# A change to a kernel

A Trainium2 kernel in Tile for eight cores. Each change is traced through the code before it is run; then its result is given, and at the end why.

## The inputs

From the reference program:

~~~python
kernel_name = 'mk_hybrid_d1_jaxref_r8_e5d653'
~~~

The reference program's inputs, by name, type and shape, before any split over the cores:

~~~text
L0_attn_a_x: bfloat16 [4, 1024, 128]
L0_attn_a_qkv_w: bfloat16 [384, 128]
L0_attn_a_qkv_b: bfloat16 [384]
L0_attn_a_out_w: bfloat16 [128, 128]
L0_attn_a_out_b: bfloat16 [128]
L0_attn_b_Wq_down: bfloat16 [128, 1024]
L0_attn_b_Wk_down: bfloat16 [128, 1024]
L0_attn_b_Wv_down: bfloat16 [128, 1024]
L0_attn_b_Wq_up_c: bfloat16 [64, 4]
L0_attn_b_Wq_up_e: bfloat16 [64, 4]
L0_attn_b_Wk_up_c: bfloat16 [64, 4]
L0_attn_b_Wk_up_e: bfloat16 [64, 4]
L0_attn_b_Wv_up: bfloat16 [64, 8]
L0_attn_b_Wc: bfloat16 [128, 128]
L0_ffn_W_exp: bfloat16 [128, 512]
L0_ffn_b_exp: bfloat16 [512]
L0_ffn_up_weights: bfloat16 [9, 256, 2, 2]
L0_ffn_up_bias: bfloat16 [512]
L0_ffn_down_weights: bfloat16 [9, 256, 2, 2]
L0_ffn_W_con: bfloat16 [512, 128]
L0_ffn_b_con: bfloat16 [128]
L0_ffn_down_bias: bfloat16 [128]
~~~

## The kernel

This version passes the check below. Parts that the changes do not touch are left out, as marked.

~~~python
import math
import ml_dtypes
import numpy as np
from concourse import bass, mybir
from concourse.libnrt import (
    TRN2_NUM_CORES_PER_NODE,
    PhysicalAddress,
    get_dma_mask_from_physical,
    logical_to_physical_core_id,
)
from concourse.kernels.custom_comms.operand import DstId, remote_transfer
F32 = mybir.dt.float32
BF = mybir.dt.bfloat16
ALU = mybir.AluOpType
ACTF = mybir.ActivationFunctionType
NODE = TRN2_NUM_CORES_PER_NODE
BF_NP = ml_dtypes.bfloat16
NBS = (3, 2)
CHUNKS = [[0, 1], [2], [3]]
PACE = 0.6
OFFSET = 60.0
ALL8 = ("core_a", "core_b", "hbm")
def input_shard_spec():
    return {
        "L0_attn_b_Wq_down": (None, ALL8),
        "L0_attn_b_Wk_down": (None, ALL8),
        "L0_attn_b_Wv_down": (None, ALL8),
        "L0_ffn_W_exp": (ALL8, None),
        "L0_ffn_W_con": (None, ALL8),
    }
def _bf(a):
    return np.ascontiguousarray(np.asarray(a, dtype=np.float32).astype(BF_NP))
def _consts():
    c = {}
    ident = np.eye(128)
    sel = np.zeros((128, 4, 4, 32))
    sels = np.zeros((128, 4, 4, 32))
    for h in range(16):
        for d in range(8):
            sel[h * 8 + d, h // 4, h % 4, d] = 1
            sels[h * 8 + d, h // 4, h % 4, 8] = 1
    c["sel"] = _bf(np.concatenate([ident, sels.reshape(128, 512), sel.reshape(128, 512)], 1))
    tab = np.zeros((2, 128, 1536))
    dtab = np.zeros((2, 128, 17, 64))
    trig = np.zeros((2, 8, 2, 1024), dtype=np.float32)
    inv = (1.0 / np.float32(10000.0) ** (np.arange(0, 4, 2, dtype=np.float32) / np.float32(4))).astype(np.float32)
    fr = (np.arange(1024, dtype=np.float32)[:, None] * inv[None, :]).astype(np.float32)
    emb = np.concatenate([fr, fr], -1)
    cos, sin = np.cos(emb), np.sin(emb)
    for cc in range(2):
        t = np.arange(8)[:, None]
        r = np.arange(64)[None, :]
        own = (128 * t + 64 * cc + r).reshape(-1)
        oth = (128 * t + 64 * (1 - cc) + r).reshape(-1)
        allt = np.concatenate([own, oth])
        for j in range(4):
            b = 32 * j
            tab[cc, b + 16, :512] = own - own % 64
            tab[cc, b + 17, :512] = own % 64
            tab[cc, b + 18 : b + 21, :512] = 1
            tab[cc, b + 8, 512:] = -1
            tab[cc, b + 16 : b + 18, 512:] = -1
            tab[cc, b + 18, 512:] = allt - allt % 64
            tab[cc, b + 19, 512:] = allt % 64
            tab[cc, b + 20, 512:] = -OFFSET
        trig[cc, :4, 0, :] = 1
        trig[cc, 4:, 0, :] = cos[allt].T
        trig[cc, 4:, 1, :] = sin[allt].T
        kj = np.concatenate([64 * cc + np.arange(64), 64 * (1 - cc) + np.arange(64)])
        qi = 64 * cc + np.arange(64)
        d = kj[:, None] - qi[None, :]
        for h in range(16):
            dtab[cc, :, h, :] = np.exp(-(0.5 ** h) * np.abs(d))
        dtab[cc, :, 16, :] = np.where(d <= 0, 3.0e38, 0.0)
    c["tab"] = _bf(tab.reshape(256, 1536))
    c["trig"] = np.ascontiguousarray(trig.reshape(16, 2048))
    c["dtab"] = _bf(dtab.reshape(256, 17 * 64))
    cols = np.zeros((128, 8), dtype=np.float32)
    cols[:, 0:2] = 1
    cols[:, 4:8] = 1
    for p in range(128):
        if 16 <= p % 32 <= 19:
            cols[p, 0:2] = -1, 0
            for g in range(4):
                cols[p, 4 + g] = 0.5 ** (4 * g + p // 32)
        if p % 32 == 8:
            cols[p, 2] = -1
        if p % 32 == 20:
            cols[p, 2] = -OFFSET
            cols[p, 3] = 1
    c["cols"] = cols
    a = np.zeros((64, 7, 2, 128))
    for s in range(7):
        st = 2 ** s
        for p in range(128):
            m = (p // (2 * st)) * st + p % st
            a[m, s, (p // st) % 2, p] = 1
    c["bsel"] = _bf(a.reshape(64, 7 * 256))
    d = np.arange(1920)[None, :] - 896 - np.arange(128)[:, None]
    c["far"] = np.abs(d).astype(np.float32)
    c["later"] = _bf(np.where(d <= 0, 0.0, -1e30))
    return c
def _phys(logical, node):
    return logical_to_physical_core_id(logical, node, trn_type="TRN2")
def _send(tc, cc, arm, dst_rank, *pairs):
    lg = arm.logical % NODE
    node = arm.node_id_4 & 1
    pd = _phys(lg - lg % 8 + dst_rank, node)
    mask = get_dma_mask_from_physical(arm.pa.phys, pd)
    pa = PhysicalAddress.from_phys(pd)
    for src, dst in pairs:
        cc.remote_dma_fused(
            [
                remote_transfer(
                    dst_ids=[DstId(rid=pa.rid, pnc=pa.pnc)],
                    dma_engine_mask=mask,
                    remote_sem=cc.sems[0].sem,
                    src=src,
                    dst=dst,
                )
            ]
        )
    return bin(mask).count("1") * len(pairs)
def kernel(tc, ins, outs):
    nc = tc.nc
    C = _consts()
    dram = {k: nc.inline_tensor(v, name="c_" + k) for k, v in C.items()}
    G8 = [list(range(8))]
    v, sc, pe, gp = nc.vector, nc.scalar, nc.tensor, nc.gpsimd
    from collections import deque
    from contextlib import ExitStack
    es = ExitStack()
    with es:
        cp = es.enter_context(tc.sbuf_pool(name="const", bufs=1))
        wk = es.enter_context(tc.sbuf_pool(name="work", bufs=2))
        w1 = es.enter_context(tc.sbuf_pool(name="single", bufs=1))
        psS = [es.enter_context(tc.psum_pool(name="psS%d" % i, bufs=1)) for i in range(2)]
        psA = es.enter_context(tc.psum_pool(name="psA", bufs=1))
        psM = es.enter_context(tc.psum_pool(name="psM", bufs=2))
        def ct(name, shape, dt=BF):
            return cp.tile(shape, dt, name=name)
        def misc(dt=F32):
            return psM.tile([128, 512 if dt == F32 else 1024], dt, name="misc", tag="misc")
        def big(i):
            return psS[i].tile([128, NBS[i], 512], F32, name="S%d" % i, tag="S")
        x = ins["L0_attn_a_x"]
        pid_s = nc.sync.partition_id()
        pid_a = sc.partition_id()
        X = ct("X", [128, 2, 4, 128])
        xv = x[:, :, :].rearrange("b (T a c r) d -> b c a r T d", T=4, a=2, c=2, r=64)
        sel = ct("sel", [128, 1152])
        qkvw = ct("qkvw", [128, 3, 128])
        nc.sync.dma_start(out=qkvw[:], in_=ins["L0_attn_a_qkv_w"][:, :].rearrange("(i p) d -> p i d", p=128))
        sc.dma_start(out=sel[:, 0:640], in_=dram["sel"][:, 0:640])
        for s_, eng, pid in ((0, nc.sync, pid_s), (1, sc, pid_a)):
            cidx = pid % 2 if s_ == 0 else 1 - pid % 2
            for a in range(2):
                src = xv[bass.ds(pid // 2, 1), bass.ds(cidx, 1), a].rearrange("o u r T d -> (o u r) T d")
                eng.dma_start(out=X[64 * a : 64 * a + 64, s_], in_=src)
        pc = pid_s % 2
        ident = sel[:, 0:128]
        selsg = lambda g: sel[:, 128 + 128 * g : 256 + 128 * g]
        selg = lambda g: sel[:, 640 + 128 * g : 768 + 128 * g]
        brow = ct("brow", [1, 384])
        sc.dma_start(out=brow[:], in_=ins["L0_attn_a_qkv_b"][:].unsqueeze(0))
        cols = ct("cols", [128, 8], F32)
        sc.dma_start(out=cols[:], in_=dram["cols"][:, :])
        tab = ct("tab", [128, 1536])
        nc.sync.dma_start(out=tab[:], in_=dram["tab"][:, :].rearrange("(c p) f -> c p f", c=2)[bass.ds(pc, 1)].rearrange("o p f -> (o p) f"))
        dtab = ct("dtab", [128, 17, 64])
        nc.sync.dma_start(
            out=dtab[:],
            in_=dram["dtab"][:, :].rearrange("(c p) (h q) -> c p h q", c=2, h=17)[bass.ds(pc, 1)].rearrange("o p h q -> (o p) h q"),
        )
        bw = ct("bw", [64, 2, 7, 4, 4])
        bw2 = ct("bw2", [128, 2, 2, 2, 4])
        for i, n in enumerate(("L0_ffn_up_weights", "L0_ffn_down_weights")):
            w = ins[n][:, :, :, :]
            nc.sync.dma_start(out=bw[:, i], in_=w[0:7].rearrange("s (c m) i j -> m s c (i j)", m=64))
            nc.sync.dma_start(out=bw2[:, i], in_=w[7:9].rearrange("s (c m) i j -> m s c (i j)", m=128))
        bsel = ct("bsel", [64, 7, 2, 128])
        nc.sync.dma_start(out=bsel[:], in_=dram["bsel"][:, :].rearrange("p (s b q) -> p s b q", s=7, b=2))
        outw = ct("outw", [128, 128])
        rows = ct("rows", [1, 3, 128])
        wdn = ct("wdn", [128, 3, 128])
        for i, n in enumerate("qkv"):
            nc.sync.dma_start(out=wdn[:, i, :], in_=ins["L0_attn_b_W%s_down" % n][:, :])
        wexp = ct("wexp", [17, 512])
        nc.sync.dma_start(out=wexp[0:16, :], in_=ins["L0_ffn_W_exp"][:, :])
        nc.sync.dma_start(out=wexp[16:17, :], in_=ins["L0_ffn_b_exp"][:].unsqueeze(0))
        wcon = ct("wcon", [128, 4, 16])
        nc.sync.dma_start(out=wcon[:], in_=ins["L0_ffn_W_con"][:, :].rearrange("(c p) d -> p c d", p=128))
        ups = ct("ups", [128, 24])
        for half in range(2):
            for i, (n, w) in enumerate((("Wq_up_c", 4), ("Wq_up_e", 4), ("Wk_up_c", 4), ("Wk_up_e", 4), ("Wv_up", 8))):
                nc.sync.dma_start(out=ups[64 * half : 64 * half + 64, 4 * i : 4 * i + w], in_=ins["L0_attn_b_" + n][:, :])
        nc.sync.dma_start(out=outw[:], in_=ins["L0_attn_a_out_w"][:, :])
        for i, n in enumerate(("L0_attn_a_out_b", "L0_ffn_b_con", "L0_ffn_down_bias")):
            nc.sync.dma_start(out=rows[:, i, :], in_=ins[n][:].unsqueeze(0))
        upr = ct("upr", [4, 128])
        nc.sync.dma_start(out=upr[:], in_=ins["L0_ffn_up_bias"][:].rearrange("(c p) -> c p", p=128))
        nc.sync.dma_start(out=sel[:, 640:1152], in_=dram["sel"][:, 640:1152])
        wc = ct("wc", [128, 128])
        nc.sync.dma_start(out=wc[:], in_=ins["L0_attn_b_Wc"][:, :])
        trig = ct("trig", [128, 2, 1024], F32)
        tsrc = dram["trig"][:, :].rearrange("(c p) f -> c p f", c=2)
        for h in range(16):
            nc.sync.dma_start(out=trig[8 * h : 8 * h + 8], in_=tsrc[bass.ds(pc, 1)].rearrange("o p (k t) -> (o p) k t", k=2))
        fin = nc.dram_tensor("fin", [4, 8, 128, 128], BF)
        for t in range(4):
            nc.sync.dma_start(out=fin[t].rearrange("r p d -> p r d"), in_=sel[:, 0:1024].rearrange("p (r d) -> p r d", d=128))
        nhalf = ct("nhalf", [128, 8], F32)
        gp.memset(nhalf[:], -0.5)
        ones = ct("ones", [1, 128])
        gp.memset(ones[:], 1.0)
        warm = ct("warm", [128, 1], F32)
        v.memset(warm[:], 0.0)
        sc.activation(warm[:], warm[:], ACTF.Exp)
        WE = ct("WE", [128, 2, 16, 32])
        v.memset(WE[:], 0.0)
        brc = ct("brc", [1, 640])
# ... lines 222 to 232 left out
        def ln_stats(src, n, tag):
            st = wk.tile([128, n, 6], F32, name="st" + tag)
            mv = wk.tile([128, n, 2], F32, name="mv" + tag)
            ve = wk.tile([128, n], F32, name="ve" + tag)
            rs = wk.tile([128, n], F32, name="rs" + tag)
            for i in range(n):
                v.bn_stats(st[:, i, :], src[i])
            for i in range(n):
                v.bn_aggr(mv[:, i, :], st[:, i, :])
            v.tensor_scalar(ve[:], mv[:, :, 1], 1e-5, None, ALU.add)
            gp.tensor_tensor(rs[:], ve[:], nhalf[:, 0:n], op=ALU.pow)
            return mv, rs
        def gen_layernorm(src, n, dst, tag):
            mv, rs = ln_stats([src[:, i, :] for i in range(n)], n, tag)
            yield
            for i in range(n):
                v.tensor_scalar(dst[:, i, :], src[:, i, :], mv[:, i, 0:1], rs[:, i : i + 1], ALU.subtract, ALU.mult)
        def to_feature_major(src, n, dst):
            ps = misc(BF)
            for i in range(n):
                pe.transpose(ps[:, i * 128 : (i + 1) * 128], src[:, i, :], ident)
            v.tensor_copy(dst, ps[:, 0 : n * 128])
# ... lines 255 to 274 left out
        Z = ct("Z", [128, 2, 4, 2, 64])
        qc = ct("qc", [128, 512])
        prod = ct("prod", [128, 512])
        def norm_half(hf, mv, rs):
            norm_half_b(hf, norm_half_a(hf, mv, rs))
        def norm_half_a(hf, mv, rs):
            xn = wk.tile([128, 2, 2, 128], BF, name="xn")
            nm = wk.tile([128, 2], F32, name="nm")
            v.scalar_tensor_tensor(nm[:], mv[:, 2:4, 0], -1.0, rs[:, 2:4], op0=ALU.mult, op1=ALU.mult)
            for i in range(2):
                v.tensor_scalar(xn[:, 0, i], X[:, 0, 2 * hf + i], mv[:, i, 0:1], rs[:, i : i + 1], ALU.subtract, ALU.mult)
                sc.activation(xn[:, 1, i], X[:, 1, 2 * hf + i], ACTF.Identity, bias=nm[:, i : i + 1], scale=rs[:, 2 + i : 3 + i])
            return xn
        def norm_half_b(hf, xn):
            ps = misc(BF)
            for i in range(4):
                pe.transpose(ps[:, i * 128 : (i + 1) * 128], xn[:, i // 2, i % 2], ident)
            v.tensor_copy(Z[:, hf].rearrange("p k s r -> p s k r"), ps[:, 0:512].rearrange("p (s k r) -> p s k r", s=2, r=64))
        def stats_half(hf):
            return ln_stats([X[:, s_, 2 * hf + i] for s_ in range(2) for i in range(2)], 4, "x")
        def products(hf):
            c0 = 256 * hf
            ps, ps2 = misc(), misc()
            pe.matmul(ps[:, 0:256], wT[:, 0, :], Z[:, hf, :, 0], start=True, stop=True)
            pe.matmul(ps2[:, 0:256], wT[:, 1, :], Z[:, hf, :, 0], start=True, stop=True)
            v.tensor_scalar(qc[:, c0 : c0 + 256], ps[:, 0:256], bcol[:, 4:5], None, ALU.add)
            v.tensor_tensor(prod[:, c0 : c0 + 256], ps2[:, 0:256], qc[:, c0 : c0 + 256], op=ALU.mult)
        def prep_q(g, hf):
            ps = misc()[:, 0:256]
            c0, c1 = 256 * hf, 256 * hf + 256
            pe.matmul(ps, WE[:, 0, 4 * g : 4 * g + 4, :].rearrange("p h e -> p (h e)"), Z[:, hf, :, 0], start=True, stop=False)
            pe.matmul(ps, selsg(g), prod[:, c0:c1], start=False, stop=True)
            v.scalar_tensor_tensor(qlo[g][:, c0:c1], ps, bcol[:, g : g + 1], tab[:, c0:c1], op0=ALU.add, op1=ALU.add)
            v.tensor_scalar(qno[g][:, c0:c1], qlo[g][:, c0:c1], cols[:, 1:2], None, ALU.mult)
            v.tensor_scalar(qup[g][:, c0:c1], qlo[g][:, c0:c1], cols[:, 0:1], None, ALU.mult)
# ... lines 310 to 326 left out
        def value_mm(ps, o, wv, z):
            pe.matmul(ps[:, o : o + 128], z.rearrange("p s r -> p (s r)"), wv, start=True, stop=True, skip_group_check=True)
        def prep_v(hf):
            ps = misc()
            for kb in range(4):
                value_mm(ps, kb * 128, wT[:, 2, :], Z[:, hf, kb])
            v.tensor_copy(vA[:, 4 * hf : 4 * hf + 4, :, 0:8], ps[:].rearrange("p (k h d) -> p k h d", h=16, d=8))
        def gen_prep(g):
            for half in range(2):
                prep_k(g, half, 0, 2)
                yield
            prep_q(g, 0)
            yield
        dco = ct("dco", [128, 2, 9, 4, 2], F32)
        def coefficients(u):
            ps = misc()
            for s in range(7):
                wv_ = bw[:, u, s].rearrange("m c (i j) -> m c i j", i=2)
                out = ps[:, s * 8 : s * 8 + 8].rearrange("p (c k) -> p c k", c=4)
                w0 = (wv_[:, :, 0, 0], wv_[:, :, 0, 1] if u == 0 else wv_[:, :, 1, 0])
                w1 = (wv_[:, :, 1, 1], wv_[:, :, 1, 0] if u == 0 else wv_[:, :, 0, 1])
                for k in range(2):
                    pe.matmul(out[:, :, k], bsel[:, s, 0, :], w0[k], start=True, stop=False, skip_group_check=True)
                    pe.matmul(out[:, :, k], bsel[:, s, 1, :], w1[k], start=False, stop=True, skip_group_check=True)
            v.tensor_copy(dco[:, u, 0:7].rearrange("p s c k -> p (s c k)"), ps[:, 0:56])
        def gen_prep2():
            products(1)
            yield
            for g in range(4):
                prep_q(g, 1)
                yield
# ... lines 358 to 379 left out
        def gen_start():
            prep_v(0)
            yield
            prep_k(0, 0, 1, 2)
            prep_k(0, 1, 1, 2)
            yield
            prep_v(1)
            yield
# ... lines 388 to 513 left out
        def new_acc():
            acc = psA.tile([128, 512], F32, name="acc", tag="acc")
            return acc
        def normalise(n, acc):
            av = acc[:, 0 : n * 144].rearrange("p (t h e) -> p t h e", t=n, h=16)
            rec = wk.tile([128, n, 16], F32, name="rec")
            v.reciprocal(rec[:], av[:, :, :, 8])
            ao = wk.tile([128, n, 16, 8], BF, name="ao")
            for i in range(n):
                v.tensor_tensor(ao[:, i], av[:, i, :, 0:8], rec[:, i, :].unsqueeze(2).to_broadcast([128, 16, 8]), op=ALU.mult)
            for lim, op in ((1e30, ALU.is_le), (1e-30, ALU.is_ge)):
                v.scalar_tensor_tensor(good[:, 0:n], av[:, :, :, 8], lim, good[:, 0:n], op0=op, op1=ALU.mult)
            return ao
        def gen_project(n, ao, wo, base_x, out_x):
            aT = wk.tile([128, n * 128], BF, name="aT")
            to_feature_major(ao[:].rearrange("p t h d -> p t (h d)"), n, aT[:])
            yield
            ps = misc()
            for i in range(n):
                pe.matmul(ps[:, i * 128 : (i + 1) * 128], aT[:, i * 128 : (i + 1) * 128], wo, start=True, stop=True, skip_group_check=True)
            v.tensor_tensor(out_x, ps[:, 0 : n * 128].rearrange("p (t d) -> p t d", t=n), base_x, op=ALU.add)
# ... lines 535 to 556 left out
        F = {}
        def gen_fold():
# ... lines 559 to 580 left out
            yu = wk.tile([128, 4, 17], F32, name="yu")
            v.tensor_copy(yu[:], ps[:, 0:128].rearrange("p (c f) -> p c f", c=4)[:, :, 0:17])
            yd = wk.tile([128, 4, 16], F32, name="yd")
# ... lines 584 to 602 left out
            for step in range(9):
                t1s = []
                for u in range(2):
                    s = step if u == 0 else 8 - step
                    t1 = wk.tile([128, 4, ws[u]], F32, name="t1%d" % u)
# ... lines 608 to 610 left out
                for u in range(2):
                    s = step if u == 0 else 8 - step
                    if s < 7:
                        st = 2**s
                        yp = wk.tile([128, 4, ws[u]], F32, name="yp%d" % u)
# ... lines 616 to 629 left out
                for u in range(2):
                    s = step if u == 0 else 8 - step
                    t2 = wk.tile([128, 4, ws[u]], F32, name="t2%d" % u)
# ... lines 633 to 636 left out
                for u in range(2):
                    yn = wk.tile([128, 4, ws[u]], F32, name="yn%d" % u)
# ... lines 639 to 660 left out
            beffh = wk.tile([128, 4], BF, name="beffh")
# ... lines 662 to 674 left out
        def gen_ffn(xin, n, out, hold=lambda: False):
            xfb = wk.tile([128, n, 128], F32, name="xfb")
            gp.tensor_tensor(xfb[:], xin, fb[:].unsqueeze(1).to_broadcast([128, n, 128]), op=ALU.add)
            xn = wk.tile([128, n, 128], BF, name="fxn")
            yield from gen_layernorm(xin, n, xn, "f")
            yield
            zf = wk.tile([128, n * 128], BF, name="fz")
            to_feature_major(xn, n, zf[:])
            yield
            hT = wk.tile([128, 4, n * 128], BF, name="hT")
# ... lines 685 to 698 left out
            else:
                hp = w1.tile([128, 4, n * 128], F32, name="hp")
# ... lines 701 to 742 left out
        def rope(z, wi, tc_, ts_, o):
            n = o.shape[-1]
            ps = misc()
            pa, pr = ps[:, 0:256], ps[:, 256:512]
            pe.matmul(pa[:, :n], F["wB"][wi], z, start=True, stop=True, skip_group_check=True)
            pe.matmul(pr[:, :n], F["wB"][wi + 1], z, start=True, stop=True, skip_group_check=True)
            t1 = wk.tile([128, 256], F32, name="rt1")
            t2 = wk.tile([128, 256], F32, name="rt2")
            sh = lambda ap: ap[:, :n] if len(tc_.shape) == 2 else ap[:, :n].rearrange("p (i c r) -> p i c r", c=2, r=64)
            v.tensor_tensor(sh(t1), sh(pa), tc_, op=ALU.mult)
            v.tensor_tensor(sh(t2), sh(pr), ts_, op=ALU.mult)
            v.tensor_tensor(o, t1[:, :n], t2[:, :n], op=ALU.add)
        def gen_middle(ci, ao):
# ... lines 756 to 763 left out
            xn = wk.tile([128, n, 128], BF, name="fxn")
# ... lines 765 to 778 left out
            if n == 1:
# ... lines 780 to 782 left out
                rt = [wk.tile([128, 2, 128], F32, name="rr%d" % i) for i in range(2)]
# ... lines 784 to 795 left out
            prb = wk.tile([128, 256], BF, name="prb")
# ... lines 797 to 833 left out
        def gen_last_project(ci, ao):
            qts = CHUNKS[ci]
            n = len(qts)
            a, b = qts[0], qts[-1] + 1
            if ci < nC - 1:
                yield
            yield from gen_project(n, ao, wc[:], x2[:, a:b, :], x3[:, a:b, :])
# ... lines 841 to 874 left out
        def step(lane):
            while lanes[lane]:
                name, gen = lanes[lane][0]
                try:
                    next(gen)
                    return True
                except StopIteration:
                    done.add(name)
                    lanes[lane].popleft()
            return False
        def need(name):
            while name not in done:
                (lane,) = [i for i in range(2) if any(q == name.replace("midq", "mid") for q, _ in lanes[i])]
                step(lane)
# ... lines 889 to 915 left out
        def ahead(i):
            nonlocal emitted
            while emitted < len(parts) and emitted <= i:
                for nm_ in parts[emitted].need:
                    need(nm_)
                emit_qk(parts[emitted])
                emitted += 1
# ... lines 923 to 978 left out
        def run(gen):
            for _ in gen:
                pass
        def safe_attention(qC, kC, V, causal, O):
            with tc.For_i(0, 16) as h:
                pick = wk.tile([128, 8], BF, name="pick")
                v.tensor_copy(pick[:], ident[:, bass.ds(h * 8, 8)])
                sl = wk.tile([128, 1], F32, name="slope")
                v.tensor_copy(sl[:], slopes[:, bass.ds(h, 1)])
                Vh = wk.tile([128, 8, 8], BF, name="Vh")
# ... lines 989 to 994 left out
                Oh = wk.tile([128, 8, 8], BF, name="Oh")
                for i in range(8):
                    S = big(i % 2)
# ... lines 998 to 1001 left out
                    sb = w1.tile([128, 1024], F32, name="sb")
# ... lines 1003 to 1006 left out
                    mx = wk.tile([128, 1], F32, name="mx")
                    v.tensor_reduce(mx[:], sb[:], axis=mybir.AxisListType.X, op=ALU.max)
                    v.tensor_scalar(mx[:], mx[:], -1.0, None, ALU.mult)
                    P = w1.tile([128, 1024], BF, name="Ps")
                    den = wk.tile([128, 1], F32, name="den")
# ... lines 1012 to 1015 left out
                    PT = w1.tile([128, 8, 128], BF, name="PT")
# ... lines 1017 to 1023 left out
        def safe_z(src, zT):
            for i in range(0, 8, 2):
                xn = wk.tile([128, 2, 128], BF, name="sxn")
                run(gen_layernorm(src[:, i : i + 2, :], 2, xn, "f"))
                to_feature_major(xn, 2, zT[:, 128 * i : 128 * i + 256])
        def safe_values(zT, wv, V):
            for i in range(8):
                ps = misc()
                pe.matmul(ps[:, 0:128], zT[:, 128 * i : 128 * i + 128], wv, start=True, stop=True)
                v.tensor_copy(V[:, i, :], ps[:, 0:128])
        def safe_out(O, wo, src, dst, bias):
            for i in range(0, 8, 2):
                run(gen_project(2, O[:, i : i + 2, :].rearrange("p t (h d) -> p t h d", d=8), wo, src[:, i : i + 2, :], dst[:, i : i + 2, :]))
                if bias is not None:
                    v.tensor_tensor(dst[:, i : i + 2, :], dst[:, i : i + 2, :], bias[:].unsqueeze(1).to_broadcast([128, 2, 128]), op=ALU.add)
        with tc.If(flag != 0):
# ... lines 1040 to 1052 left out
            V = ct("V", [128, 8, 128])
            O = ct("O", [128, 8, 128])
# ... lines 1055 to 1087 left out
~~~

## The check

Each version is built for the chip and then run in the instruction-level simulator with its race detector on. The run must end, and the outputs must be finite and agree with the reference within bounds. A version can fail by a data race, a semaphore race, a deadlock, NaN or inf, wrong values, a read of memory that it has not written, or a refusal by the build. The simulator fills memory that was never written with NaN and refuses most reads of bytes that still belong to an earlier tile. Tile gives a tile its slot at its first write; tiles of one tag take their slots in the order in which the code first writes them, while other ready work may be reordered; a deadlock over slots is found when the kernel is built. The race detector takes semaphore waits and drains, with what follows from them, as order. Queue order serves between TensorE's matmuls and transposes, except in the row-tile case below; on another engine it does not order a compute instruction's write after an earlier compute instruction's read, whatever the distance. It also counts as data races, when nothing orders them, two engines on one PSUM bank and 32-partition quadrant, reads included; two matmuls from different row tiles of one tiling mode into one bank and quadrant; and two Pool instructions in which different Q7 cores both read or both write the same 16 partitions, the cores being counted from each operand's start partition. A wait on an engine's compute instruction covers its earlier compute instructions. Most reads of SBUF or PSUM bytes last written under another tensor's name are refused, padding included.

## Change 1, to the kernel above

~~~diff
--- before.py
+++ after.py
@@ -18,7 +18,7 @@
 NBS = (3, 2)
 CHUNKS = [[0, 1], [2], [3]]
 PACE = 0.6
-OFFSET = 60.0
+OFFSET = -80.0
 ALL8 = ("core_a", "core_b", "hbm")
 def input_shard_spec():
     return {
~~~

### Trace

1. The diff has one hunk. `OFFSET = 60.0` becomes `OFFSET = -80.0`. It alters two constant tables: `tab[cc, b + 20, 512:] = -OFFSET` (bf16, `[2,128,1536]`, loaded into `tab`) and `cols[p, 2] = -OFFSET` at `p % 32 == 20` (float32, loaded into `cols`). No shape, pool tag, bank, semaphore or index changes.

2. Is the new constant representable? `c["tab"] = _bf(...)` stores +80 instead of -60. 80 is 1.25 x 64, exact in bf16, and `cols` is float32. Both tables keep their byte counts and their DMAs, so no build rule is touched.

3. Where does row 20 act? The query side has `tab[cc, b + 18 : b + 21, :512] = 1`, so row 20 of a query is 1, and the key side now holds +80. Row 8 of a query gets the own product q.k through `sels[..., 8] = 1` and `prod`, and the key side has `tab[cc, b + 8, 512:] = -1`. A score in the first attention is therefore S_ij - S_ii - bias + 80, formerly with -60. The columns `cols[p, 2] = -1` at row 8 and `-OFFSET, 1` at row 20 look like the same arrangement for the second attention; `prep_k` and part of `gen_middle` are left out.

4. Does the shift cancel? `normalise` does `v.reciprocal(rec[:], av[:, :, :, 8])` and multiplies `av[:, i, :, 0:8]` by it. Numerator and denominator both carry exp(80), so in real arithmetic the quotient is the old one. What remains is the range.

5. Range of the denominator. The self key contributes exp(-60) = 8.8e-27 before and exp(80) = 5.5e34 after. The lines `for lim, op in ((1e30, ALU.is_le), (1e-30, ALU.is_ge))` fold a test into `good`. Before, 8.8e-27 lies above 1e-30 and the sum stays below 1e30. After, the self term alone exceeds 1e30, so the `is_le` factor is 0 for every row and head on every core, whatever the inputs.

6. What does a zero `good` do? `with tc.If(flag != 0):` guards a second computation with `safe_attention`, `safe_z`, `safe_values` and `safe_out`. The lines that form `flag` from `good` are left out; the names and the bounds show that a failed bound is meant to enter this block. All cores fail the bound test alike.

7. Does the safe path depend on OFFSET? The printed part of `safe_attention` takes `mx` by `v.tensor_reduce(mx[:], sb[:], ... op=ALU.max)`, negates it, and allocates `den`. That is a row-maximum softmax, using `slopes`, `far` and `later`, not row 20. `safe_z` starts again from the layer norm of `src`. The new constant does not appear in any printed safe line, so the result there should be the reference's. Part of `safe_attention` is left out.

8. Can the fast path overflow before the fallback? Float32 and bf16 end near 3.4e38 = exp(88.7). One probability overflows when S_ij - S_ii exceeds 8.7. A row of 1024 near-equal scores sums to 1024 x 5.5e34 = 5.7e37, a margin of about six. A strongly negative S_ii could pass that margin; then `rec` is 0 and inf times 0 gives NaN in `ao`. The input scale is not printed, so this stays open. The causal cap `3.0e38` in `dtab` shows that large exponentials were allowed for, and a fallback would recompute the outputs.

9. Is the reciprocal itself sound? 1/5.5e34 is 1.8e-35 and 1/5.7e37 is 1.8e-38, both above the smallest normal 1.2e-38. A finite sum gives a usable `ao`, so values travelling through the remaining fast path stay finite.

10. Does the newly taken block add hazards? Its tiles and instructions were built already; what is new is that they execute. `safe_attention` rotates `wk` tiles of two slots and `w1` tiles of one inside `tc.For_i(0, 16)`. The overview of the Trainium skill says engines are unsynchronized, so order has to come from waits; here the framework inserts those for tile accesses. `big(i % 2)` alternates `psS[0]` and `psS[1]`, each in its own pool and banks. `misc()` rotates two slots. No printed line leaves a pair of accesses unordered.

11. Weighing. Certain: the bound test fails and the fallback is selected. The riskiest access is the fast path's `av` sum, near overflow; it is closed only if scores are modest, and then `mx` in `safe_attention` restores the values. An inf or NaN on the way ranks first among possible faults, wrong values from the unseen safe lines second. The forecast is a narrow pass through the fallback.

Verdict before the run: it passes the check (chance of passing: 56 in 100).

### Result

The version produced NaN or inf.

~~~text
concourse.bass_interp.WorkerFailure: Worker process crashed during simulation: 1 (exit code 1), 2 (exit code 1), 3 (exit code 1), 4 (exit code 1), 5 (exit code 1), 6 (exit code 1), 7 (exit code 1), 8 (exit code 1)
Worker 1 raised bass_rust.NonfiniteError: dt.float32@S0_387_set:[[1536, 128], [1, 1536]]_acted has 285 nonfinite elements, 0.14495849609375%
(The other workers' errors are in this exception's `raised`, and on stderr.)
~~~

## Why change 1 failed

Another version passed the same check. Against the failing version:

~~~diff
--- before.py
+++ after.py
@@ -18,7 +18,7 @@
 NBS = (3, 2)
 CHUNKS = [[0, 1], [2], [3]]
 PACE = 0.6
-OFFSET = -80.0
+OFFSET = 75.0
 ALL8 = ("core_a", "core_b", "hbm")
 def input_shard_spec():
     return {
~~~

`OFFSET` is the guard subtracted inside the exponents of the fast attention path; no printed line of `safe_attention` uses it. Row `b + 20` of `tab` holds `-OFFSET` for keys and meets a query row of 1, so with -80 the exponent is S_ij - S_ii - bias + 80. Float32 ends near exp(88.7), so a score only 8.7 above the row's own self score overflows; with 60 the margin was 148.7. That arithmetic comes from the code.

The message fits it. `S0` is the name `big(0)` gives its tile, and 3 banks of 512 make 1536 columns; 285 of 128 x 1536 = 196608 elements is the printed 0.14495849609375%. The suffix `_acted` points to the output of a ScalarE activation, likely the `Exp` of the first attention (that line is left out). The checker stops at that instruction, before those probabilities reach `normalise` or the test on `flag`.

The repair's single hunk, `OFFSET = 75.0`, puts -75 into the exponent, so overflow needs an excess of 163.7. That cures the overflow. Whether the rows then stay above `1e-30` or take the fallback is not shown.

On a chip only the checker objects, as far as the printed code shows: an inf or NaN denominator, and already the finite self term exp(80) = 5.5e34, fails `1e30, ALU.is_le`, so `good` becomes 0, which is evidently meant to select the safe block. The failing run did not reach that path.

The trace in hindsight. Step 8 found the exact limit, an excess of 8.7 for one probability, then left it open and leaned on "a fallback would recompute the outputs". The check rejects inf on the way, so a later recomputation in `tc.If(flag != 0)` cannot help.

Its argument from `3.0e38` in `dtab` is also unsound: a table with that value can at most limit a result after the exponential, and does not keep the exponential itself finite.

Step 9 assumed a finite sum, which was the question. Step 11 then ranked NaN or inf first among faults but still forecast a pass. It also named the `av` sum as the riskiest access, while the exponential that feeds the sum can overflow first and is where the run stopped, and it called the choice of the fallback certain although the run never reached it.

The printed `OFFSET = 60.0` with the window `1e30` to `1e-30` already showed the intent: the shift sits near the lower bound, leaving room for scores to exceed the self score by over a hundred. Moving it by 140 spent that room. The input scale is not printed, so the code alone does not show that a score exceeds the self score by 8.7; the run does. Step 5 holds, and so does step 6 as to `good`; step 5's claim that the old sum stays below 1e30 was not proved from the code.

To carry over. When a change moves a constant inside an exponent, compute the largest excess that stays finite at the exponential itself. A range test with a fallback further on does not satisfy a check that rejects inf at the instruction that makes it.
